# A change to a kernel

A Trainium2 kernel in raw Bass for eight cores. Each change is traced through the code before it is run; then its result is given, and at the end why.

## The inputs

From the reference program:

~~~python
kernel_name = 'mk_seq_postln_d1_jaxref_1024_d42590'
def setup_inputs(seed: int = 0):
    np.random.seed(seed)
    _w = jnp.asarray
    def _L0_attn_setup():
        import jax, jax.numpy as jnp
        import numpy as np
        NUM_HEADS = 16
        NEG = -1000000000.0
        def _split_heads(t, h):
            *lead, s, hd = t.shape
            return jnp.swapaxes(t.reshape(*lead, s, h, hd // h), -3, -2)
        key = jax.random.key(seed)
        ks = jax.random.split(key, 5)
        B, S, D = (4, 2048, 1024)
        scale = 1.0 / np.sqrt(D)
        return {'x': jax.random.normal(ks[0], (B, S, D), dtype=jnp.float32), 'WQ': jax.random.normal(ks[1], (D, D), dtype=jnp.float32) * scale, 'WK': jax.random.normal(ks[2], (D, D), dtype=jnp.float32) * scale, 'WV': jax.random.normal(ks[3], (D, D), dtype=jnp.float32) * scale, 'WO': jax.random.normal(ks[4], (D, D), dtype=jnp.float32) * scale}
    _L0_attn_in = _L0_attn_setup()
    def _L0_ffn_setup():
        import jax, jax.numpy as jnp
        import numpy as np
        EPS_RMS = 1e-06
        EPS_ACT = 1e-05
        def simple_rms_norm(x):
            ms = jnp.mean(jnp.square(x), axis=-1, keepdims=True)
            return x * jax.lax.rsqrt(ms + EPS_RMS)
        def activation_quant(x):
            absmax = jnp.max(jnp.abs(jax.lax.stop_gradient(x)), axis=-1, keepdims=True)
            scale = 127.0 / jnp.clip(absmax, EPS_ACT, None)
            q = jnp.clip(jnp.round(x * scale), -128.0, 127.0) / scale
            return x + jax.lax.stop_gradient(q - x)
        key = jax.random.key(seed)
        k1, k2, k3 = jax.random.split(key, 3)
        B, S, D_IN, D_OUT = (8, 8192, 1024, 1024)
        x = jax.random.normal(k1, (B, S, D_IN), dtype=jnp.float32)
        w_int8 = jax.random.randint(k2, (D_OUT, D_IN), -128, 128, dtype=jnp.int32)
        weight_scale = jnp.float32(127.0 / 0.06)
        bias = jax.random.normal(k3, (D_OUT,), dtype=jnp.float32) * 0.01
        return {'x': x, 'w_int8': w_int8, 'weight_scale': weight_scale, 'bias': bias}
    _L0_ffn_in = _L0_ffn_setup()
    _d = {
        "L0_attn_x": _L0_attn_in["x"],
        "L0_attn_WQ": _L0_attn_in["WQ"],
        "L0_attn_WK": _L0_attn_in["WK"],
        "L0_attn_WV": _L0_attn_in["WV"],
        "L0_attn_WO": _L0_attn_in["WO"],
        "L0_ffn_w_int8": _L0_ffn_in["w_int8"],
        "L0_ffn_weight_scale": _L0_ffn_in["weight_scale"],
        "L0_ffn_bias": _L0_ffn_in["bias"],
    }
    _x0 = _d["L0_attn_x"]
    _d["L0_attn_x"] = jax.random.normal(jax.random.fold_in(jax.random.key(seed), 1), (16, 2048, 1024), dtype=_x0.dtype)
    del _x0
    return _d
~~~

## The kernel

This version passes the check below.

~~~python
import numpy as np
from contextlib import ExitStack
import concourse.bass as bass
import concourse.mybir as mybir
from concourse.bass_utils import run_bass_kernel_spmd
F32 = mybir.dt.float32
F16 = mybir.dt.float16
BF16 = mybir.dt.bfloat16
I32 = mybir.dt.int32
AF = mybir.ActivationFunctionType
ALU = mybir.AluOpType
AX = mybir.AxisListType
NCORE = 8
BPC = 2
S = 2048
D = 1024
EXP_SHIFT = -15.0
RNE = 1536.0
NCH = 8
NZ = 4
VS = 66
BASE = 16512
SIZES = (("wq", 16384), ("wk", 16384), ("wv", 16384), ("wo", 16384),
         ("w8", 16384), ("kt", 32768), ("vx", 33792), ("xt", 8192),
         ("qo", 16384), ("pt", 8192), ("os", 2048), ("z", 4096 * NZ),
         ("q16", 2048), ("qt8", 4096), ("bias", 4096), ("mask", 256),
         ("iot", 512), ("sm", 1024))
OFF = {}
_o = BASE
for _n, _s in SIZES:
    OFF[_n] = _o
    _o += _s
assert _o <= 229344, _o
class Filler:
    def __init__(self, name, ns, ready, pieces, done):
        self.name = name
        self.ns = ns
        self.ready = ready
        self.pieces = pieces
        self.done = done
def build_nc():
    nc = bass.Bass("TRN2", target_bir_lowering=False)
    x_h = nc.dram_tensor("x", [BPC, S, D], F32, kind="ExternalInput")
    xt_h = nc.dram_tensor("xt", [BPC, D, S], F32, kind="ExternalInput")
    wq_h = nc.dram_tensor("wqt", [D, D], F32, kind="ExternalInput")
    wk_h = nc.dram_tensor("wkt", [D, D], F32, kind="ExternalInput")
    wv_h = nc.dram_tensor("wvt", [D, D], F32, kind="ExternalInput")
    wo_h = nc.dram_tensor("wot", [D, D], F32, kind="ExternalInput")
    w8_h = nc.dram_tensor("w8t", [D, D], I32, kind="ExternalInput")
    ws_h = nc.dram_tensor("wsc", [1, 1], F32, kind="ExternalInput")
    bias_h = nc.dram_tensor("bias", [1, D], F32, kind="ExternalInput")
    y_h = nc.dram_tensor("y", [BPC, S, D], F32, kind="ExternalOutput")
    with ExitStack() as ctx:
        e = ctx.enter_context
        def at(name, shape, dtype, key, skip=0):
            return nc.alloc_sbuf_tensor_at(name, shape, dtype,
                                           offset=OFF[key] + skip)
        WQ = at("WQ", [128, 8192], BF16, "wq")
        WK = at("WK", [128, 8192], BF16, "wk")
        WV = at("WV", [128, 8192], BF16, "wv")
        WO = at("WO", [128, 8192], BF16, "wo")
        W8 = at("W8", [128, 8192], BF16, "w8")
        KT = at("KT", [128, 16384], BF16, "kt")
        VX = at("VX", [128, 16 * 16 * VS], BF16, "vx")
        XT0 = at("XT0", [128, 4096], BF16, "vx", 12 * 16 * VS * 2)
        XT1 = at("XT1", [128, 4096], BF16, "xt")
        QO = at("QO", [128, 8192], BF16, "qo")
        PT = at("PT", [128, 4096], BF16, "pt")
        OS = at("OS", [128, 1024], BF16, "os")
        Z = at("Z", [128, NZ * 1024], F32, "z")
        Q16 = at("Q16", [128, 1024], F16, "q16")
        QB = at("QB", [128, 1024], BF16, "q16")
        O6 = at("O6", [128, 1024], BF16, "q16")
        QT8 = at("QT8", [128, 2048], BF16, "qt8")
        BIAS = at("BIAS", [128, 1024], F32, "bias")
        MASK = at("MASK", [128, 128], BF16, "mask")
        IOT = at("IOT", [128, 128], I32, "iot")
        SM = at("SM", [128, 256], F32, "sm")
        EB = SM[:, 160:161]
        WS127 = SM[:, 161:162]
        WSB = SM[:, 162:163]
        NHALF = SM[:, 164:166]
        RINV = SM[:, 168:184]
        ps = e(nc.psum_tensor("ps", [128, 4096], F32))
        sem = {k: e(nc.semaphore("sem_" + k)) for k in
               ("t", "v", "s", "m", "x0a", "x0b", "xt", "xv", "wo", "w8", "cb", "bi")}
        for j in range(4):
            sem["wk%d" % j] = e(nc.semaphore("sem_wk%d" % j))
            sem["wq%d" % j] = e(nc.semaphore("sem_wq%d" % j))
        for j in range(2):
            sem["wv%d" % j] = e(nc.semaphore("sem_wv%d" % j))
        for j in range(8):
            sem["ot%d" % j] = e(nc.semaphore("sem_ot%d" % j))
        sem["tr"] = e(nc.semaphore("sem_tr"))
        for j in range(NZ):
            sem["xl%d" % j] = e(nc.semaphore("sem_xl%d" % j))
            sem["ys%d" % j] = e(nc.semaphore("sem_ys%d" % j))
        block = e(nc.Block())
        ops = {k: [] for k in ("t", "v", "s", "g", "y")}
        count = {k: 0 for k in sem}
        known = {k: {} for k in ops}
        def emit(engine, fn):
            ops[engine].append(fn)
        def bump(key, n=1):
            count[key] += n
            return (key, count[key])
        def wait(engine, *toks):
            for key, val in toks:
                if known[engine].get(key, 0) >= val:
                    continue
                known[engine][key] = val
                emit(engine, lambda eng, s=sem[key], val=val:
                     eng.wait_ge(s, val))
        def ap(t, off, *dims):
            return bass.AP(t, off, [list(d) for d in dims])
        def wslice(w_h, W, c0, c1, key):
            def f(eng):
                src = ap(w_h, c0, (D, 128), (128 * D, 8), (1, c1 - c0))
                dst = ap(W, c0, (8192, 128), (1024, 8), (1, c1 - c0))
                eng.dma_start(dst, src).then_inc(sem[key], 16)
            emit("g", f)
            return bump(key, 16)
        def xt_load(dst_t, g, k0, k1, key):
            b, qc = g // 4, g % 4
            def f(eng):
                src = ap(xt_h, b * D * S + k0 * 128 * S + qc * 512,
                         (S, 128), (128 * S, k1 - k0), (1, 512))
                dst = ap(dst_t, k0 * 512, (4096, 128), (512, k1 - k0),
                         (1, 512))
                eng.dma_start(dst, src).then_inc(sem[key], 16)
            emit("g", f)
            return bump(key, 16)
        tok_xt = {}
        tok_w = {}
        x0a = xt_load(XT0, 0, 0, 4, "x0a")
        tok_w["k", 0] = wslice(wk_h, WK, 0, 256, "wk0")
        x0b = xt_load(XT0, 0, 4, 8, "x0b")
        tok_w["q", 0] = wslice(wq_h, WQ, 0, 256, "wq0")
        tok_xt[0] = (x0a, x0b)
        for j in range(1, 4):
            tok_w["k", j] = wslice(wk_h, WK, 256 * j, 256 * j + 256,
                                   "wk%d" % j)
            tok_w["q", j] = wslice(wq_h, WQ, 256 * j, 256 * j + 256,
                                   "wq%d" % j)
        for j in range(2):
            tok_w["v", j] = wslice(wv_h, WV, 512 * j, 512 * j + 512,
                                   "wv%d" % j)
        tok_xt[1] = (xt_load(XT1, 1, 0, 8, "xt"),)
        tok_w["o"] = wslice(wo_h, WO, 0, 1024, "wo")
        tok_w["8"] = wslice(w8_h, W8, 0, 1024, "w8")
        def f(eng):
            eng.iota(IOT[:, :], [[1, 128]],
                     channel_multiplier=-1).then_inc(sem["m"], 1)
        emit("g", f)
        tok_iota = bump("m")
        def f(eng):
            eng.dma_start(WSB, ap(ws_h, 0, (0, 128), (1, 1))
                          ).then_inc(sem["cb"], 16)
        emit("y", f)
        tok_cb = bump("cb", 16)
        def f(eng):
            eng.memset(EB, EXP_SHIFT)
            eng.memset(NHALF, -0.5)
            eng.memset(ap(VX, 64, (256 * VS, 128), (VS, 12 * 16), (1, 1)),
                       1.0).then_inc(sem["v"], 1)
        emit("v", f)
        tok_const = bump("v")
        wait("v", tok_cb, tok_iota)
        def f(eng):
            eng.tensor_single_scalar(MASK[:, :], IOT[:, :], 0.0, ALU.is_ge)
            eng.tensor_scalar(WS127, WSB, 1.0 / 127.0, None,
                              ALU.mult).then_inc(sem["v"], 1)
        consts_fn = f
        ops["v"], vhead = [], ops["v"]
        st = {"now": 0.0, "debt": 0.0, "evac": 0, "open": None, "dve": 0.0,
              "hold": 0.0}
        timed = []
        bg = []
        def later(ns, fn):
            timed.append((st["now"] + ns, len(timed), fn))
        def spend(ns):
            st["now"] += ns
            while True:
                due = [x for x in timed if x[0] <= st["now"]]
                if not due:
                    break
                x = min(due)
                timed.remove(x)
                x[2]()
            while (bg and st["now"] >= st["hold"]
                   and (st["dve"] <= st["now"] or len(bg) > 12)):
                cost, fn = bg.pop(0)
                dve_load(cost)
                fn()
        def dve_load(ns):
            st["dve"] = max(st["dve"], st["now"] - 800.0) + ns
        bank_free = {0: (), 1: ()}
        bank_time = {0: -1.0, 1: -1.0}
        main = []
        def bank_of(n):
            return ps[:, 3072 + n * 512:3072 + n * 512 + 512]
        def take(lst):
            for k, fl in enumerate(lst):
                if fl.ready():
                    return lst.pop(k)
            return None
        def open_bank(fl):
            held = st["open"][1] if st["open"] is not None else None
            n = min((k for k in (0, 1) if k != held),
                    key=lambda k: bank_time[k])
            wait("t", *bank_free[n])
            return [fl, n, list(fl.pieces(n))]
        def issue(cur):
            fl, n, pieces = cur
            ns, fn = pieces.pop(0)
            fn()
            st["now"] += ns
            if not pieces:
                bank_free[n] = (fl.done(n),)
                bank_time[n] = st["now"]
                if cur is st["open"]:
                    st["open"] = None
            spend(0.0)
            return ns
        def step():
            if st["open"] is None:
                fl = take(main)
                if fl is None:
                    return 0.0
                st["open"] = open_bank(fl)
            return issue(st["open"])
        def fill(budget):
            st["debt"] += budget
            while st["debt"] > 200.0:
                ns = step()
                if ns == 0.0:
                    st["debt"] = 0.0
                    break
                st["debt"] -= ns
        def left():
            n = sum(fl.ns for fl in main)
            if st["open"] is not None:
                n += sum(p[0] for p in st["open"][2])
            return n
        def force(name):
            if st["open"] is not None and st["open"][0].name == name:
                while st["open"] is not None:
                    step()
            for fl in main:
                if fl.name == name:
                    main.remove(fl)
                    cur = open_bank(fl)
                    while cur[2]:
                        issue(cur)
                    return
        def eight(n, lhs, rhs, toks):
            out = bank_of(n)
            def piece(p):
                def go():
                    if p == 0:
                        wait("t", *toks())
                    def f(eng):
                        for kk in (2 * p, 2 * p + 1):
                            mm = eng.matmul(out, lhs(kk), rhs(kk),
                                            start=(kk == 0), stop=(kk == 7),
                                            skip_group_check=True)
                        if p == 3:
                            mm.then_inc(sem["t"], 1)
                    emit("t", f)
                    if p == 3:
                        bump("t")
                return go
            return [(432.0, piece(p)) for p in range(4)]
        def t_tok():
            return ("t", count["t"])
        def evac_engine(g):
            qc = g % 4
            st["evac"] += 1
            i = st["evac"]
            if g < 0:
                return "s" if i % 2 else "v"
            if qc == 0:
                return "s"
            if qc == 1:
                return "s" if i % 2 else "v"
            return "v"
        def copy_out(engine, dst, src, key):
            if engine == "s":
                emit("s", lambda eng: eng.copy(dst, src).then_inc(
                    sem["s"], 1))
            else:
                dve_load(750.0)
                emit("v", lambda eng: eng.tensor_copy(dst, src).then_inc(
                    sem["v"], 1))
            return bump(engine)
        tok_q, tok_k, tok_v = {}, {}, {}
        state = {"g": -1}
        in_v = (0, 2, 5)
        def xt_of(g):
            return XT0 if g in in_v else XT1
        def proj_filler(which, g, i):
            W = WQ if which == "q" else WK
            X = xt_of(g)
            def pieces(n):
                return eight(
                    n,
                    lambda kk: W[:, kk * 1024 + i * 128:
                                 kk * 1024 + i * 128 + 128],
                    lambda kk: X[:, kk * 512:kk * 512 + 512],
                    lambda: (tok_w[which, i // 2],) + tok_xt[g])
            def done(n):
                en = evac_engine(state["g"])
                if which == "q":
                    sl = (g * 8 + i) % 16
                    dst = QO[:, sl * 512:sl * 512 + 512]
                else:
                    c0 = i * 2048 + (g % 4) * 512
                    dst = KT[:, c0:c0 + 512]
                wait(en, t_tok())
                tok = copy_out(en, dst, bank_of(n), en)
                (tok_q if which == "q" else tok_k)[g, i] = tok
                proj_left[g] -= 1
                if proj_left[g] == 0:
                    later(2500.0, lambda: next_xt(g, t))
                t = t_tok()
                return tok
            def ready():
                if g not in xt_there:
                    return False
                if which == "q" and g >= 2:
                    return wo_left.get(g - 2, 8) == 0
                if which == "k" and g == 4:
                    return state["s_done"].get(3, -1) >= i
                return True
            return Filler((which, g, i), 1728.0, ready, pieces, done)
        def v_filler(g, r, dc):
            X = xt_of(g)
            def pieces(n):
                return eight(
                    n,
                    lambda kk: X[:, kk * 512 + r * 128:
                                 kk * 512 + r * 128 + 128],
                    lambda kk: WV[:, kk * 1024 + dc * 512:
                                  kk * 1024 + dc * 512 + 512],
                    lambda: (tok_w["v", dc],) + tok_xt[g])
            def done(n):
                en = evac_engine(state["g"])
                row = (g % 4) * 4 + r
                dst = ap(VX, row * 16 * VS + dc * 8 * VS, (256 * VS, 128),
                         (VS, 8), (1, 64))
                src = ap(ps, 3072 + n * 512, (4096, 128), (64, 8),
                         (1, 64))
                wait(en, t_tok())
                tok = copy_out(en, dst, src, en)
                tok_v[g, r, dc] = tok
                proj_left[g] -= 1
                t = t_tok()
                if proj_left[g] == 0:
                    later(2500.0, lambda: next_xt(g, t))
                return tok
            def ready():
                if g not in xt_there:
                    return False
                if g == 4:
                    return state["o_done"].get(3, -1) >= dc * 4 + 3
                return True
            return Filler(("v", g, r, dc), 1728.0, ready, pieces, done)
        proj_left = {g: 24 for g in range(NCH)}
        xt_there = {0, 1}
        def next_xt(g, t):
            if g in (2, 5):
                wait("v", t)
                emit("v", lambda eng: eng.memset(
                    ap(VX, 12 * 16 * VS + 64, (256 * VS, 128),
                       (VS, 4 * 16), (1, 1)), 1.0).then_inc(sem["v"], 1))
                tok_ones[g // 4] = bump("v")
            nxt = {0: 2, 1: 3, 3: 4, 4: 6, 6: 7}.get(g)
            if nxt is not None:
                wait("g", t)
                tok_xt[nxt] = (xt_load(xt_of(nxt), nxt, 0, 8,
                                       "xv" if nxt in in_v else "xt"),)
                later(12000.0, lambda: xt_there.add(nxt))
        tok_ones = {}
        def xt5_load(t):
            wait("g", t)
            tok_xt[5] = (xt_load(XT0, 5, 0, 8, "xv"),)
            later(12000.0, lambda: xt_there.add(5))
        subs = [(g, 0, 4) for g in range(NCH - 1)]
        subs += [(NCH - 1, 0, 2), (NCH - 1, 2, 1), (NCH - 1, 3, 1)]
        units = []
        for su, (g, q0, nq) in enumerate(subs):
            first_k = 4 * (g % 4) + q0
            for hp in range(8):
                if nq == 4:
                    kinds = ["d0", "d1", "d2"] + list(range(first_k))
                elif nq == 2:
                    kinds = ["e"] + list(range(0, first_k, 2))
                else:
                    kinds = ["f"] + list(range(first_k % 4, first_k, 4))
                for kd in kinds:
                    units.append((su, hp, kd))
        tok_exp, tok_pv, tok_mask = {}, {}, {}
        tok_oe, tok_ot = {}, {}
        def s_matmuls(u):
            su, hp, kd = units[u]
            g, q0, nq = subs[su]
            k0 = 4 * (g % 4) + q0
            if nq == 1:
                keys = ([k0] + list(range(k0 % 4)) if kd == "f"
                        else list(range(kd, kd + 4)))
                return [(k, j * 128, q0 * 128, 128)
                        for j, k in enumerate(keys)]
            if nq == 2:
                if kd == "e":
                    return [(k0, 0, q0 * 128, 256),
                            (k0 + 1, 256, q0 * 128 + 128, 128)]
                return [(kd, 0, q0 * 128, 256), (kd + 1, 256, q0 * 128, 256)]
            if kd == "d0":
                return [(k0, 0, 0, 512)]
            if kd == "d1":
                return [(k0 + 1, 128, 128, 384), (k0 + 3, 0, 384, 128)]
            if kd == "d2":
                return [(k0 + 2, 256, 256, 256)]
            return [(kd, 0, 0, 512)]
        def emit_s(u):
            su, hp, kd = units[u]
            g = subs[su][0]
            b = g // 4
            if u >= 2:
                st["now"] = max(st["now"], exp_end[u - 2] + 100.0)
            force(("q", g, hp))
            force(("k", g, hp))
            mm = s_matmuls(u)
            wait("t", tok_q[g, hp],
                 *[tok_k[b * 4 + k // 4, hp] for k, _, _, _ in mm])
            if u >= 2:
                wait("t", tok_exp[u - 2])
            else:
                wait("t", tok_const)
            sl = (g * 8 + hp) % 16
            def f(eng):
                for k, c0, q0, n in mm:
                    for s_ in range(2):
                        p0 = 64 * s_
                        last = eng.matmul(
                            ps[:, (u % 2) * 1024 + s_ * 512 + c0:
                               (u % 2) * 1024 + s_ * 512 + c0 + n],
                            KT[p0:p0 + 64, hp * 2048 + k * 128:
                               hp * 2048 + k * 128 + 128],
                            QO[p0:p0 + 64, sl * 512 + q0:
                               sl * 512 + q0 + n],
                            start=True, stop=True, skip_group_check=True)
                last.then_inc(sem["t"], 1)
            emit("t", f)
            tok = bump("t")
            if u + 1 == len(units) or units[u + 1][1] != hp:
                state["s_done"][su] = hp
            wait("s", tok)
            if u >= 4:
                wait("s", tok_pv[u - 4])
            elif u == 0:
                wait("s", tok_const)
            pt0 = (u % 4) * 1024
            s0 = (u % 2) * 1024
            if kd in ("d2", "e", "f"):
                c0, nc_ = {"d2": (256, 256), "e": (0, 384),
                           "f": (0, 128 * len(mm))}[kd]
                dst = ap(PT, pt0 + c0, (4096, 128), (512, 2), (1, nc_))
                src = ap(ps, s0 + c0, (4096, 128), (512, 2), (1, nc_))
            else:
                dst = PT[:, pt0:pt0 + 1024]
                src = ps[:, s0:s0 + 1024]
            emit("s", lambda eng: eng.activation(
                dst, src, AF.Exp, bias=EB, scale=0.125
            ).then_inc(sem["s"], 1))
            tok_exp[u] = bump("s")
            cols = sum(n for _, _, _, n in mm)
            exp_end[u] = (max(exp_end.get(u - 1, 0.0), st["now"] + 600.0)
                          + 60.0 + 1.97 * cols)
            if kd in ("d0", "d1", "d2", "e", "f"):
                wait("g", tok_exp[u], tok_consts2[0])
                m0, step_, nb = {"d0": (0, 128, 1), "d1": (0, 128, 2),
                                 "d2": (256, 128, 1), "e": (0, 256, 2),
                                 "f": (0, 128, 1)}[kd]
                blk = ap(PT, pt0 + m0, (4096, 128), (512, 2), (step_, nb),
                         (1, 128))
                msk = ap(MASK, 0, (128, 128), (0, 2), (0, nb), (1, 128))
                emit("g", lambda eng: eng.tensor_tensor(
                    blk, blk, msk, ALU.mult).then_inc(sem["m"], 1))
                tok_mask[u] = bump("m")
            spend(100.0 + 216.0)
        def pv_lists(u):
            su, hp, kd = units[u]
            g, q0, nq = subs[su]
            k0 = 4 * (g % 4) + q0
            if kd == "e":
                return [(k0, 1, 128)], [(k0, 0, 0), (k0 + 1, 1, 256)]
            if nq == 1:
                if kd == "f":
                    return ([(k, 0, 128 + k * 128) for k in range(k0 % 4)],
                            [(k0, 0, 0)])
                return [(kd + j, 0, j * 128) for j in range(4)], []
            if nq == 2:
                return [(kd + j, q, j * 256 + q * 128)
                        for j in range(2) for q in range(2)], []
            if kd == "d0":
                return [(k0, q, q * 128) for q in (1, 2, 3)], [(k0, 0, 0)]
            if kd == "d1":
                return ([(k0 + 1, 2, 256), (k0 + 1, 3, 384)],
                        [(k0 + 1, 1, 128), (k0 + 3, 3, 0)])
            if kd == "d2":
                return [(k0 + 2, 3, 384)], [(k0 + 2, 2, 256)]
            return [(kd, q, q * 128) for q in range(4)], []
        pv_count = {}
        exp_end = {}
        def o_place(su, hp):
            nq = subs[su][2]
            if nq == 4:
                return 2048, 512, False
            return 2048 + ((su * 8 + hp) % 2) * 512, nq * 65, True
        def emit_pv(u, items, last_of_unit):
            su, hp, kd = units[u]
            g, q0, nq = subs[su]
            b = g // 4
            if not items:
                return
            n0 = pv_count.get((su, hp), 0)
            pv_count[su, hp] = n0 + len(items)
            first_k = 4 * (g % 4) + q0
            total = first_k * nq + nq * (nq + 1) // 2
            i = su * 8 + hp
            if n0 == 0 and i:
                back = 2 if nq < 4 and subs[(i - 2) // 8][2] < 4 else 1
                wait("t", tok_oe[(i - back) // 8, (i - back) % 8])
            o_at, o_head, one = o_place(su, hp)
            wait("t", tok_exp[u])
            for k, _, _ in items:
                key = (b * 4 + k // 4, k % 4, hp // 4)
                force(("v",) + key)
                wait("t", tok_v[key])
                if k >= 12:
                    wait("t", tok_ones[b])
            pt0 = (u % 4) * 1024
            items = list(items)
            def f(eng):
                for j, (k, q, c0) in enumerate(items):
                    for s_ in range(2):
                        h = hp * 2 + s_
                        last = eng.matmul(
                            ps[:, o_at + s_ * o_head + q * 65:
                               o_at + s_ * o_head + q * 65 + 65],
                            PT[:, pt0 + s_ * 512 + c0:
                               pt0 + s_ * 512 + c0 + 128],
                            VX[:, (k * 16 + h) * VS:(k * 16 + h) * VS + 65],
                            start=(n0 + j == 0 and not (one and s_)),
                            stop=(n0 + j == total - 1
                                  and not (one and not s_)),
                            skip_group_check=True)
                last.then_inc(sem["t"], 1)
            emit("t", f)
            tok = bump("t")
            if last_of_unit:
                tok_pv[u] = tok
            if pv_count[su, hp] == total:
                st["hold"] = 0.0
                o_out(su, hp)
            elif total - pv_count[su, hp] <= 4:
                st["hold"] = st["now"] + 2000.0
            spend(60.0 * len(items))
        def o_out(su, hp):
            g, q0, nq = subs[su]
            i = su * 8 + hp
            state["o_done"][su] = hp
            if (g, hp) == (3, 7):
                pv_end = t_tok()
                later(2000.0, lambda: xt5_load(pv_end))
            wait("v", t_tok())
            if su:
                wait("v", tok_ot[(i - 2) // 8, (i - 2) % 8])
            out, o_row, o0 = OS, 1024, (i % 2) * 512
            if su == 0 and i >= 2:
                out, o_row, o0 = ((O6, 1024, (i - 2) * 512) if i < 4 else
                                  (QT8, 2048, (i - 4) * 512))
            r0 = 168 + (i % 2) * 8
            o_at, o_head, _ = o_place(su, hp)
            def f(eng):
                eng.reciprocal(ap(SM, r0, (256, 128), (4, 2), (1, nq)),
                               ap(ps, o_at + 64, (4096, 128), (o_head, 2),
                                  (65, nq)))
                eng.drain()
                eng.tensor_tensor(
                    ap(out, o0, (o_row, 128), (64, 2), (128, nq), (1, 64)),
                    ap(ps, o_at, (4096, 128), (o_head, 2), (65, nq), (1, 64)),
                    ap(SM, r0, (256, 128), (4, 2), (1, nq), (0, 64)),
                    ALU.mult).then_inc(sem["v"], 1)
            emit("v", f)
            dve_load(350.0 + 160.0 * nq)
            tok_oe[su, hp] = bump("v")
            wait("y", tok_oe[su, hp])
            c0 = ((g * 8 + hp) % 16) * 512 + q0 * 128
            key = "ot%d" % (i % 2 if i >= 8 else i)
            emit("y", lambda eng: eng.dma_start_transpose(
                ap(QO, c0, (8192, 128), (128, nq), (1, 128)),
                out[:, o0:o0 + nq * 128]).then_inc(sem[key], 16))
            tok_ot[su, hp] = bump(key, 16)
            if hp == 7:
                later(5500.0 if su < len(subs) - 1 else 3800.0, lambda: state["ot_all"].add(su))
        tok_x, tok_store, tok_sm, tok_q16, tok_qt8 = {}, {}, {}, {}, {}
        tok_sm2, tok_out = {}, {}
        tflag = {"qt8": set(), "resid": set()}
        wo_left = {}
        def zt(n, c0=0, c1=1024):
            z0 = (n % NZ) * 1024
            return Z[:, z0 + c0:z0 + c1]
        def sm(n, c0, c1):
            s0 = (n % 4) * 40
            return SM[:, s0 + c0:s0 + c1]
        def rows(t_h, n, c0=0, c1=D):
            g, r = n // 4, n % 4
            return ap(t_h, (g // 4) * S * D + ((g % 4) * 512 + r * 128) * D
                      + c0, (D, 128), (1, c1 - c0))
        def x_load(n):
            if n >= 4 * NCH:
                return
            if n >= NZ:
                wait("y", tok_store[n - NZ])
            key = "xl%d" % (n % NZ)
            emit("y", lambda eng: eng.dma_start(
                zt(n), rows(x_h, n)).then_inc(sem[key], 16))
            tok_x[n] = bump(key, 16)
        def wo_filler(n, dc):
            g, r = n // 4, n % 4
            su = g if g < NCH - 1 else g + max(0, r - 1)
            def pieces(m):
                return eight(
                    m,
                    lambda kk: QO[:, ((g * 8 + kk) % 16) * 512 + r * 128:
                                  ((g * 8 + kk) % 16) * 512 + r * 128 + 128],
                    lambda kk: WO[:, kk * 1024 + dc * 512:
                                  kk * 1024 + dc * 512 + 512],
                    lambda: (tok_w["o"],) + tuple(tok_ot[su, h]
                                                  for h in range(8)))
            def done(m):
                wo_left[g] = wo_left.get(g, 8) - 1
                wait("v", t_tok(), tok_x[n])
                dve_load(750.0)
                z = zt(n, dc * 512, dc * 512 + 512)
                emit("v", lambda eng: eng.scalar_tensor_tensor(
                    z, bank_of(m), 1.0, z, ALU.mult, ALU.add
                ).then_inc(sem["v"], 1))
                tok = bump("v")
                z_half(n, dc)
                if dc == 1:
                    z_stats(n)
                return tok
            return Filler(("wo", n, dc), 1728.0,
                          lambda: su in state["ot_all"] and n in tok_x,
                          pieces, done)
        def z_half(n, j):
            z = zt(n, j * 512, j * 512 + 512)
            def stats(eng):
                eng.drain()
                eng.bn_stats(sm(n, 16 + 6 * j, 22 + 6 * j), z)
            def high(eng):
                eng.tensor_reduce(sm(n, 2 + j, 3 + j), z, AX.X, ALU.max)
            def low(eng):
                eng.tensor_reduce(sm(n, 4 + j, 5 + j), z, AX.X, ALU.min)
            for f in (stats, high, low):
                bg.append((690.0, lambda f=f: emit("v", f)))
        def z_stats(n):
            def col(j):
                return sm(n, j, j + 1)
            def f(eng):
                eng.drain()
                eng.bn_aggr(sm(n, 0, 2), sm(n, 16, 28))
                eng.tensor_tensor(col(2), col(2), col(3), ALU.max)
                eng.tensor_tensor(col(4), col(4), col(5), ALU.min)
                eng.drain()
                eng.tensor_scalar(col(30), col(1), 1e-5, None, ALU.add)
                eng.tensor_scalar(col(31), col(1), 1.0 + 1e-6, 1e-11,
                                  ALU.mult, ALU.add)
                eng.tensor_scalar(col(12), col(0), -1.0, None, ALU.mult)
                eng.tensor_scalar(col(8), col(2), col(0), None,
                                  ALU.subtract)
                eng.tensor_scalar(col(4), col(4), col(0), -1.0,
                                  ALU.subtract, ALU.mult)
                eng.drain()
                eng.tensor_tensor(col(9), col(8), col(4),
                                  ALU.max).then_inc(sem["v"], 1)
            def go():
                emit("v", f)
                wait("g", bump("v"))
                emit("g", lambda eng: eng.tensor_tensor(
                    sm(n, 6, 8), sm(n, 30, 32), NHALF, ALU.pow).then_inc(
                        sem["m"], 1))
                tok = bump("m")
                later(1500.0, lambda: bg.insert(0, (1200.0,
                                                    lambda: scales(n, tok))))
            bg.append((1200.0, go))
        def scales(n, tok):
            def col(j):
                return sm(n, j, j + 1)
            wait("v", tok)
            def f(eng):
                eng.tensor_scalar(col(10), col(9), col(7), 1e-5,
                                  ALU.mult, ALU.max)
                eng.drain()
                eng.reciprocal(col(11), col(10))
                eng.tensor_scalar(col(15), col(10), WS127, None, ALU.mult)
                eng.drain()
                eng.tensor_scalar(col(13), col(11), col(7), 127.0,
                                  ALU.mult, ALU.mult)
                eng.drain()
                eng.tensor_scalar(col(14), col(13), col(12), RNE,
                                  ALU.mult, ALU.add).then_inc(sem["v"], 1)
            emit("v", f)
            tok_sm[n] = bump("v")
            later(1500.0, lambda: quant(n))
        def quant(n):
            if n and n - 1 not in tok_qt8:
                later(300.0, lambda: quant(n))
                return
            if state["g"] % 4 == 3:
                bg.insert(0, (1000.0, lambda: quant_v(n)))
                return
            wait("s", tok_sm[n])
            if n:
                wait("s", tok_qt8[n - 1])
            emit("s", lambda eng: eng.activation(
                Q16[:, :], zt(n), AF.Identity, bias=sm(n, 14, 15),
                scale=sm(n, 13, 14)).then_inc(sem["s"], 1))
            tok_q16[n] = bump("s")
            quantized(n, 2200.0)
        def quant_v(n):
            if n:
                wait("v", tok_qt8[n - 1])
            def f(eng):
                eng.drain()
                eng.tensor_scalar(
                    Q16[:, :], zt(n), sm(n, 13, 14), sm(n, 14, 15), ALU.mult,
                    ALU.add).then_inc(sem["v"], 1)
            emit("v", f)
            tok_q16[n] = bump("v")
            quantized(n, 0.0)
        def quantized(n, ns):
            def integers():
                wait("v", tok_q16[n])
                emit("v", lambda eng: eng.tensor_scalar(
                    QB[:, :], Q16[:, :], -RNE, None, ALU.add).then_inc(
                        sem["v"], 1))
                turn(n, bump("v"))
            later(ns, lambda: bg.insert(0, (400.0, integers)))
            def resid(j):
                wait("v", tok_q16[n], tok_bias)
                z = zt(n, j * 512, j * 512 + 512)
                emit("v", lambda eng: eng.scalar_tensor_tensor(
                    z, z, sm(n, 6, 7), BIAS[:, j * 512:j * 512 + 512],
                    ALU.mult, ALU.add))
                if j == 1:
                    tflag["resid"].add(n)
            def queue_resid():
                bg.append((750.0, lambda: resid(0)))
                bg.append((750.0, lambda: resid(1)))
            later(ns + 300.0, queue_resid)
        def turn(n, tok):
            if n >= 2 and n - 2 not in tok_ffn:
                later(300.0, lambda: turn(n, tok))
                return
            wait("y", tok)
            if n >= 2:
                wait("y", tok_ffn[n - 2])
            t0 = (n % 2) * 1024
            emit("y", lambda eng: eng.dma_start_transpose(
                ap(QT8, t0, (2048, 128), (128, 8), (1, 128)),
                QB[:, :]).then_inc(sem["tr"], 16))
            tok_qt8[n] = bump("tr", 16)
            later(4000.0, lambda: tflag["qt8"].add(n))
        tok_ffn = {}
        def ffn_filler(n, dc):
            def pieces(m):
                return eight(
                    m,
                    lambda kk: QT8[:, (n % 2) * 1024 + kk * 128:
                                   (n % 2) * 1024 + kk * 128 + 128],
                    lambda kk: W8[:, kk * 1024 + dc * 512:
                                  kk * 1024 + dc * 512 + 512],
                    lambda: (tok_w["8"], tok_qt8[n]))
            def done(m):
                if dc == 1:
                    tok_ffn[n] = t_tok()
                wait("v", t_tok(), tok_sm[n])
                dve_load(800.0)
                z = zt(n, dc * 512, dc * 512 + 512)
                def f(eng):
                    if dc == 0:
                        eng.drain()
                    eng.scalar_tensor_tensor(
                        z, bank_of(m), sm(n, 15, 16), z, ALU.mult, ALU.add
                    ).then_inc(sem["v"], 1)
                emit("v", f)
                tok = bump("v")
                y_half(n, dc)
                if dc == 1:
                    y_stats(n)
                return tok
            return Filler(("ffn", n, dc), 1728.0,
                          lambda: n in tflag["qt8"] and n in tflag["resid"],
                          pieces, done)
        def y_half(n, j):
            def f(eng):
                eng.drain()
                eng.bn_stats(sm(n, 16 + 6 * j, 22 + 6 * j),
                             zt(n, j * 512, j * 512 + 512))
            bg.append((690.0, lambda: emit("v", f)))
        def y_stats(n):
            def f(eng):
                eng.drain()
                eng.bn_aggr(sm(n, 28, 30), sm(n, 16, 28))
                eng.drain()
                eng.tensor_scalar(sm(n, 30, 31), sm(n, 29, 30), 1e-5, None,
                                  ALU.add).then_inc(sem["v"], 1)
            def go():
                emit("v", f)
                on_act = state["g"] % 4 <= 1
                wait("g", bump("v"))
                def power(eng):
                    i = eng.tensor_tensor(sm(n, 31, 32), sm(n, 30, 31),
                                          SM[:, 164:165], ALU.pow)
                    if on_act:
                        eng.drain()
                        i = eng.tensor_scalar(
                            sm(n, 32, 33), sm(n, 28, 29), sm(n, 31, 32),
                            -1.0, ALU.mult, ALU.mult)
                    i.then_inc(sem["m"], 1)
                emit("g", power)
                tok_sm2[n] = bump("m")
                later(1800.0, lambda: out(n, on_act))
            bg.append((700.0, go))
        def out(n, on_act):
            if n == 4 * NCH - 1:
                wait("s", tok_sm2[n])
                emit("s", lambda eng: eng.activation(
                    zt(n, 0, 512), zt(n, 0, 512), AF.Identity,
                    bias=sm(n, 32, 33), scale=sm(n, 31, 32)).then_inc(
                        sem["s"], 1))
                t0 = bump("s")
                wait("v", tok_sm2[n])
                emit("v", lambda eng: eng.tensor_scalar(
                    zt(n, 512, 1024), zt(n, 512, 1024), sm(n, 28, 29),
                    sm(n, 31, 32), ALU.subtract, ALU.mult).then_inc(
                        sem["v"], 1))
                store(n, bump("v"), 512, 1024)
                store(n, t0, 0, 512)
            elif on_act:
                wait("s", tok_sm2[n])
                emit("s", lambda eng: eng.activation(
                    zt(n), zt(n), AF.Identity, bias=sm(n, 32, 33),
                    scale=sm(n, 31, 32)).then_inc(sem["s"], 1))
                store(n, bump("s"))
            else:
                def go():
                    wait("v", tok_sm2[n])
                    emit("v", lambda eng: eng.tensor_scalar(
                        zt(n), zt(n), sm(n, 28, 29), sm(n, 31, 32),
                        ALU.subtract, ALU.mult).then_inc(sem["v"], 1))
                    store(n, bump("v"))
                bg.append((900.0, go))
        def store(n, tok, c0=0, c1=1024):
            wait("y", tok)
            key = "ys%d" % (n % NZ)
            emit("y", lambda eng: eng.dma_start(
                rows(y_h, n, c0, c1), zt(n, c0, c1)).then_inc(sem[key], 16))
            tok_store[n] = bump(key, 16)
            later(4000.0, lambda: x_load(n + NZ))
        state["s_done"], state["o_done"] = {}, {}
        state["ot_all"] = set()
        tok_consts2 = [None]
        ops["v"] = vhead
        emit("v", consts_fn)
        tok_consts2[0] = bump("v")
        for i in range(8):
            main.append(proj_filler("k", 0, i))
            main.append(proj_filler("q", 0, i))
        for dc in range(2):
            for r in range(4):
                main.append(v_filler(0, r, dc))
        while main or st["open"]:
            step()
        wait("y", t_tok())
        for n in range(NZ):
            x_load(n)
        emit("y", lambda eng: eng.dma_start(
            BIAS[:, :], ap(bias_h, 0, (0, 128), (1, 1024))
        ).then_inc(sem["bi"], 16))
        tok_bias = bump("bi", 16)
        def chunk_list(g):
            P = [4 * (g - 1) + r for r in range(4)]
            wo = [[wo_filler(n, dc) for dc in range(2)] for n in P] \
                if g else [[]] * 4
            ff = [[ffn_filler(n, dc) for dc in range(2)] for n in P] \
                if g else [[]] * 4
            if g + 1 < NCH:
                k = [[proj_filler("k", g + 1, i)] for i in range(8)]
                q = [[proj_filler("q", g + 1, i)] for i in range(8)]
                v = [[v_filler(g + 1, r, dc)] for dc in range(2)
                     for r in range(4)]
            else:
                k = q = v = [[]] * 8
            late = []
            if g == 3:
                order = [wo[0], wo[1], k[0], ff[0], wo[2], k[1],
                         ff[1], wo[3], k[2], q[0], ff[2],
                         q[1], k[3], q[2], ff[3], v[0], v[1], q[3],
                         v[2], v[3]]
                late = [v[4], v[5], v[6], v[7], k[4], q[4], k[5], q[5],
                        k[6], q[6], k[7], q[7]]
            else:
                order = [wo[0], wo[1], k[0], k[1], k[2], k[3], ff[0],
                         wo[2], k[4], k[5], ff[1], k[6], wo[3], k[7],
                         v[0], ff[2], v[1], v[2], v[3], ff[3],
                         v[4], v[5], v[6], v[7], q[0], q[1], q[2], q[3]]
                late = [q[4], q[5], q[6], q[7]]
                if g == NCH - 1:
                    order = [wo[0], wo[1], ff[0], wo[2], ff[1], wo[3],
                             ff[2], ff[3]]
                if g == NCH - 2:
                    order = [wo[0], wo[1], wo[2]] + order[2:7] + order[8:]
                if g == 2:
                    order, late = order + late, []
            return sum(order, []), sum(late, [])
        def behind(tiles):
            fl = [wo_filler(n, dc) for n in tiles for dc in range(2)]
            fl += [ffn_filler(n, dc) for n in tiles for dc in range(2)]
            return fl
        carry = []
        pairs = {}
        for p in range(len(units) // 2):
            pairs.setdefault(subs[units[2 * p][0]][0], []).append(p)
        npair = len(units) // 2
        def pv_pair(p, gap, between=None):
            if p < 0:
                gap()
                if between is not None:
                    between()
                gap()
                return
            c, d = 2 * p, 2 * p + 1
            cu, cm = pv_lists(c)
            du, dm = pv_lists(d)
            emit_pv(c, cu, not cm)
            if units[c][:2] != units[d][:2]:
                if cm:
                    wait("t", tok_mask[c])
                    emit_pv(c, cm, True)
                gap()
                if between is not None:
                    between()
                emit_pv(d, du, not dm)
            else:
                gap()
                if between is not None:
                    between()
                emit_pv(d, du, not dm)
                if cm:
                    wait("t", tok_mask[c])
                    emit_pv(c, cm, True)
            if dm:
                wait("t", tok_mask[d])
                emit_pv(d, dm, True)
            gap()
        for g in range(NCH):
            state["g"] = g
            mine, late = chunk_list(g)
            if g == NCH - 1:
                mine += carry
                carry = []
                tiles = [4 * g, 4 * g + 1, 4 * g + 2]
                mine += behind(tiles)
            main.extend(carry)
            main.extend(mine)
            carry = late
            gaps = [2 * len(pairs[g])]
            def gap():
                ns = left() / max(1, gaps[0])
                if g == NCH - 1:
                    ns = min(ns, 600.0)
                fill(ns)
                gaps[0] -= 1
            for p in pairs[g]:
                emit_s(2 * p)
                if g % 4 == 3:
                    pv_pair(p - 1, gap, lambda p=p: emit_s(2 * p + 1))
                else:
                    emit_s(2 * p + 1)
                    pv_pair(p - 1, gap)
        state["g"] = NCH
        def gap():
            fill(1728.0)
        pv_pair(npair - 1, gap)
        main.extend(behind([4 * NCH - 1]))
        idle = [0]
        def warm():
            if idle[0] == 0:
                wait("t", tok_exp[len(units) - 1], tok_exp[len(units) - 2])
            idle[0] += 1
            emit("t", lambda eng: eng.matmul(
                ps[:, 0:512], WO[:, 0:128], WO[:, 0:512], start=True,
                stop=True, skip_group_check=True))
        while main or st["open"] or timed or bg:
            if step() == 0.0:
                if main and idle[0] < (12 if len(main) > 2 else 57):
                    warm()
                    spend(216.0)
                else:
                    spend(100.0)
        for n in range(4 * NCH - NZ, 4 * NCH):
            wait("y", tok_store[n])
        @block.tensor
        def _(eng):
            for fn in ops["t"]:
                fn(eng)
        @block.vector
        def _(eng):
            for fn in ops["v"]:
                fn(eng)
        @block.scalar
        def _(eng):
            for fn in ops["s"]:
                fn(eng)
        @block.gpsimd
        def _(eng):
            for fn in ops["g"]:
                fn(eng)
        @block.sync
        def _(eng):
            for fn in ops["y"]:
                fn(eng)
    return nc
_NC_CACHE = None
def kernel(L0_attn_x, L0_attn_WQ, L0_attn_WK, L0_attn_WV, L0_attn_WO,
           L0_ffn_w_int8, L0_ffn_weight_scale, L0_ffn_bias):
    global _NC_CACHE
    x = np.ascontiguousarray(np.asarray(L0_attn_x, dtype=np.float32))
    xt = np.ascontiguousarray(np.swapaxes(x, 1, 2))
    wqt = np.ascontiguousarray(np.asarray(L0_attn_WQ, np.float32).T)
    wkt = np.ascontiguousarray(np.asarray(L0_attn_WK, np.float32).T)
    wvt = np.ascontiguousarray(np.asarray(L0_attn_WV, np.float32).T)
    wot = np.ascontiguousarray(np.asarray(L0_attn_WO, np.float32).T)
    w8t = np.ascontiguousarray(np.asarray(L0_ffn_w_int8, np.int32).T)
    wsc = np.asarray(L0_ffn_weight_scale, np.float32).reshape(1, 1)
    bias = np.asarray(L0_ffn_bias, np.float32).reshape(1, D)
    if _NC_CACHE is None:
        _NC_CACHE = build_nc()
    nc = _NC_CACHE
    in_maps = []
    for c in range(NCORE):
        in_maps.append({
            "x": np.ascontiguousarray(x[c * BPC:(c + 1) * BPC]),
            "xt": np.ascontiguousarray(xt[c * BPC:(c + 1) * BPC]),
            "wqt": wqt, "wkt": wkt, "wvt": wvt, "wot": wot,
            "w8t": w8t, "wsc": wsc, "bias": bias,
        })
    res = run_bass_kernel_spmd(nc, in_maps, core_ids=list(range(NCORE)))
    out = np.concatenate([np.asarray(r["y"]) for r in res.results], axis=0)
    return np.ascontiguousarray(out.astype(np.float32))
~~~

## The check

Each version is built for the chip and then run in the instruction-level simulator with its race detector on. The run must end, and the outputs must be finite and agree with the reference within bounds. A version can fail by a data race, a semaphore race, a deadlock, NaN or inf, wrong values, a read of memory that it has not written, or a refusal by the build. The simulator fills memory that was never written with NaN and refuses most reads of bytes that still belong to an earlier tile.

## Change 1, to the kernel above

~~~diff
--- before.py
+++ after.py
@@ -400,7 +400,7 @@
                 for kd in kinds:
                     units.append((su, hp, kd))
         tok_exp, tok_pv, tok_mask = {}, {}, {}
-        tok_oe, tok_ot = {}, {}
+        tok_oa, tok_oe, tok_ot = {}, {}, {}
         def s_matmuls(u):
             su, hp, kd = units[u]
             g, q0, nq = subs[su]
@@ -529,9 +529,11 @@
             first_k = 4 * (g % 4) + q0
             total = first_k * nq + nq * (nq + 1) // 2
             i = su * 8 + hp
+            before = None
             if n0 == 0 and i:
                 back = 2 if nq < 4 and subs[(i - 2) // 8][2] < 4 else 1
-                wait("t", tok_oe[(i - back) // 8, (i - back) % 8])
+                before = ((i - back) // 8, (i - back) % 8)
+                wait("t", tok_oa[before])
             o_at, o_head, one = o_place(su, hp)
             wait("t", tok_exp[u])
             for k, _, _ in items:
@@ -542,9 +544,9 @@
                     wait("t", tok_ones[b])
             pt0 = (u % 4) * 1024
             items = list(items)
-            def f(eng):
-                for j, (k, q, c0) in enumerate(items):
-                    for s_ in range(2):
+            def head(s_):
+                def f(eng):
+                    for j, (k, q, c0) in enumerate(items):
                         h = hp * 2 + s_
                         last = eng.matmul(
                             ps[:, o_at + s_ * o_head + q * 65:
@@ -556,8 +558,13 @@
                             stop=(n0 + j == total - 1
                                   and not (one and not s_)),
                             skip_group_check=True)
-                last.then_inc(sem["t"], 1)
-            emit("t", f)
+                    if s_ == 1:
+                        last.then_inc(sem["t"], 1)
+                return f
+            emit("t", head(0))
+            if before is not None:
+                wait("t", tok_oe[before])
+            emit("t", head(1))
             tok = bump("t")
             if last_of_unit:
                 tok_pv[u] = tok
@@ -588,13 +595,17 @@
                                ap(ps, o_at + 64, (4096, 128), (o_head, 2),
                                   (65, nq)))
                 eng.drain()
-                eng.tensor_tensor(
-                    ap(out, o0, (o_row, 128), (64, 2), (128, nq), (1, 64)),
-                    ap(ps, o_at, (4096, 128), (o_head, 2), (65, nq), (1, 64)),
-                    ap(SM, r0, (256, 128), (4, 2), (1, nq), (0, 64)),
-                    ALU.mult).then_inc(sem["v"], 1)
+                for s_ in range(2):
+                    eng.tensor_tensor(
+                        ap(out, o0 + s_ * 64, (o_row, 128), (128, nq),
+                           (1, 64)),
+                        ap(ps, o_at + s_ * o_head, (4096, 128), (65, nq),
+                           (1, 64)),
+                        ap(SM, r0 + s_ * 4, (256, 128), (1, nq), (0, 64)),
+                        ALU.mult).then_inc(sem["v"], 1)
             emit("v", f)
             dve_load(350.0 + 160.0 * nq)
+            tok_oa[su, hp] = bump("v")
             tok_oe[su, hp] = bump("v")
             wait("y", tok_oe[su, hp])
             c0 = ((g * 8 + hp) % 16) * 512 + q0 * 128
~~~

### Trace

1. Hunks.
- Hunk 1: adds the dict `tok_oa`.
- Hunk 2: in `emit_pv`, the first group of a (su, hp) now waits on `tok_oa[before]` instead of `tok_oe`; touches sem "v" on the PE queue, PSUM columns 2048..3071 (banks 4, 5).
- Hunks 3 and 4: the PV matmuls go head-major; `head(0)`, then `wait("t", tok_oe[before])`, then `head(1)`; the "t" increment sits on the last `s_ == 1` matmul.
- Hunk 5: in `o_out`, one `tensor_tensor` becomes two, one per head, each `then_inc(sem["v"], 1)`; two `bump("v")` calls; touches `ps`, `SM`, `OS`/`O6`/`QT8`.

2. Semaphore counts. `o_out` issues two increments of "v" and calls `bump("v")` twice: `tok_oa` = N+1 (head 0 multiply), `tok_oe` = N+2 (head 1 multiply). No other "v" instruction is emitted between `emit("v", f)` and the bumps; `dve_load` only changes `st["dve"]`. In `emit_pv`, one increment of "t" (`if s_ == 1`) matches one `bump("t")`. The Trainium skill, page "TensorE: Matmul & The Clock Gate", says matmuls start and end in program order, so the increment on the last head 1 matmul covers head 0. Counts agree on both semaphores.

3. New access patterns. For su=1, hp=0: i=8, `o0`=0, `r0`=168, `o_at`=2048, `o_head`=512, nq=4.
- Output s_=0: `OS` columns 0+128q+0..63; s_=1: 64+128q+0..63, highest 511. The old pattern (64,2),(128,nq),(1,64) names the same set.
- PSUM input s_=0: 2048+65q+0..63, up to 2306 (bank 4); s_=1: 2560..2818 (bank 5).
- `SM` input s_=0: 168..171; s_=1: 172..175. The reciprocal writes (4,2),(1,nq) from `r0`, so 168..175, and `eng.drain()` stands between it and both multiplies.
One PSUM input, one SBUF input, SBUF bf16 output, dim 0 steps 1024, 4096, 256: each one row. The two outputs are disjoint, so the second multiply needs nothing from the first. The transpose waits `wait("y", tok_oe[su, hp])`, the second increment. The arithmetic is unchanged.

4. nq=4 groups (su 0..6). `o_place` gives 2048, 512, False: head 0 in bank 4, head 1 in bank 5. `back`=1 always. Take i=1 (su=0, hp=1), `before`=(0,0). Can `head(0)` disturb what the Vector engine still reads? It writes only bank 4, after `tok_oa[0,0]`. Readers of bank 4 in `o_out(0,0)` are the reciprocal (2048+64+65q) and the s_=0 multiply. The reciprocal ends at the drain, before that multiply; the multiply's completion is `tok_oa`. After `tok_oa` only the s_=1 multiply remains, on bank 5. `head(1)` writes bank 5 after `wait("t", tok_oe[before])`. The same holds for the middle i=28 and for i=55. For i=0, `before` stays None, as there is no earlier group.

5. Start flags in head-major order, nq=4. `start=(n0 + j == 0 and not (one and s_))`. For "d0" of su=0: items (0,1),(0,2),(0,3); head 0 j=0 starts bank 4, j=1,2 find cleared bits and overwrite; head 1 does likewise in bank 5. Each bank sees its own matmuls in the same order as before, since the interleave only mixed two banks.

6. Start flags with `one`=True. The Trainium skill, page "PSUM — Partial Sum Buffer", warns that a second first-matmul flag in a bank clears the bits of an open group, and that later groups on disjoint columns overwrite where bits are clear. For su=7 (nq=2, `o_head`=130), first call: items [(12,1,128)]; head 0 starts the bank, writes `o_at`+65..129; head 1, `start` False, writes `o_at`+195..259 with clear bits. For su=8 (q0=2, k0=14, kd "f"): items k=0,1; head 0 j=0 starts, j=1 adds, at `o_at`+0..64; head 1 j=0 overwrites at 65..129, j=1 adds. The only start is still the first matmul issued. `stop` stays on the last head 1 matmul. Values hold.

7. Waits inside the small subs. i=58 (su=7, hp=2): `subs[(58-2)//8]` = `subs[7]`, nq=2, so `back`=2, `before`=(7,0). Both use bank 4 (`(i % 2) * 512`=0). `head(0)` waits only `tok_oa[7,0]`. The s_=1 multiply of (7,0) may still be reading bank 4 at 2048+130+65q+0..63 = 2178..2241 and 2243..2306. `head(0)` with item (12,1,128) writes 2048+65..2048+129 = 2113..2177, with `start=True`. The bytes are disjoint, the bank is the same.

8. The transition, i=56 (su=7, hp=0): `subs[54//8]` = `subs[6]`, nq=4, so `back`=1, `before`=(6,7). `head(0)` writes bank 4 after `tok_oa[6,7]`; the pending read is bank 5. Clean. `head(1)` then waits `tok_oe[6,7]`.
i=57 (su=7, hp=1): `subs[55//8]` = `subs[6]`, nq=4, `back`=1, `before`=(7,0). It writes bank 5, whose last reader is the s_=1 multiply of (6,7), already waited on by PE at i=56. The pending read of (7,0) is in bank 4. Clean. So i=58 is the first exposed group.

9. Does another PE wait on "v" at or above `tok_oe[7,0]` come before `head(0)` of i=58? At i=57, step 8 gives `before`=(7,0), and its first call emits `wait("t", tok_oe[before])` between the heads. PE therefore already knows `tok_oe[7,0]` when i=58 begins. Step 7 and the end of step 8 are corrected: i=58 is covered.

10. Next, i=59 (su=7, hp=3): `subs[57//8]` = `subs[7]`, `back`=2, `before`=(7,1), bank 5. PE has waited `tok_oe[7,0]` (i=57, 58) and now `tok_oa[7,1]` = `tok_oe[7,1]` − 1. `head(0)` writes 2560+65..129 = 2625..2689 with `start=True`; the s_=1 multiply of (7,1) reads 2690..2753 and 2755..2818. Same bank 5, all four quadrants. The other waits before `head(0)` are `tok_exp[u]` on "s", `tok_v[key]` and `tok_ones[b]`, both emitted long before `o_out(7,1)`. `tok_exp[u]` follows "t" tokens.

11. Can fillers close it? `open_bank` does `wait("t", *bank_free[n])`, and for wo/ffn fillers in g=7 that token is on "v". If a filler evacuated after `o_out(7,1)` has its bank reopened before i=59's first call, PE is ordered by chance. Each (7, hp) has 7 units, and `gap()` adds at most 600 ns to the debt, at most two 432 ns pieces; fillers also need `ready()`. The window between `o_out(i-2)` and the first call of i spans one group, long enough for some reopenings, but not guaranteed. The exposure repeats for i=59..79: 21 groups. For su=8 and 9 each group has 4 units, and the fillers ready there are few, as `behind` tiles need `ot_all`. Coverage of all 21 is unlikely. For su=8, head 0 writes `o_at`+0..64 while the pending read is `o_at`+65..128.

12. The PSUM page cited in step 6 says two engines on one bank and quadrant collide even at disjoint columns, and that guards go by bank, not address. A TensorE write with `start` against an unordered Vector read fits that case. No read bytes are overwritten, so the values would be right if only addresses were tracked.

13. Deadlock. The new mid-group wait names a token whose `o_out` was emitted earlier; it is the wait the group held before, moved later. No cycle arises.

14. Weighing. Counts, patterns and flags hold; the nq=4 groups are ordered by `tok_oa` and `tok_oe` per bank. In the single-bank groups from i=59, `head(0)` writes the bank that the s_=1 multiply of group i−2 may still read, with only accidental filler waits to order them. Whether the detector flags disjoint columns of one bank is the open point; bank conflicts count as races. The forecast is a data race on PSUM bank 4 or 5 in the last chunk.

Verdict before the run: it fails with a data race (chance of passing: 27 in 100).

### Result

The version failed with a data race.

~~~text
PsumBankConflict: PSUM bank conflict (core 0): PE WRITE(ps) and the earlier DVE READ(ps) both use PSUM bank 4, partitions 0-31, and nothing orders them: the earlier instruction is DVE instruction #1072 and engine PE is only synchronized with DVE instructions through #1071.
Prior Instruction I-11974 : DVE TensorTensor out=[dt.bfloat16@OS_54_set+64:[[1024, 128], [128, 2], [1, 64]]] in=[dt.float32@ps_set+2178:[[4096, 128], [65, 2], [1, 64]], dt.float32@SM_63_set+172:[[256, 128], [1, 2], [0, 64]]] op=AluOpType.mult  update:S[sem_v]++1
Current Instruction I-8301 :  PE Matmult out=[dt.float32@ps_set+2113:[[4096, 128], [1, 65]]] in=[dt.bfloat16@VX_49_set+13200:[[16896, 128], [1, 65]], dt.bfloat16@PT_53_set+128:[[4096, 128], [1, 128]]] start_tensor_calc=True stop_tensor_calc=False tile_size=(128, 128) tile_position=(0, 0) 
~~~

## Trying a fix

Step 10's fault, met at i=60: VX 13200 = 200 × 66 gives k=12, h=8. `head(0)` writes bank 4 from 2113; #1072, reading 2178 and `SM` 172, is (7,2)'s second multiply. `tok_oa` covers only #1071. Single-bank groups need `tok_oe` first; nq=4 groups may keep `tok_oa`.

~~~diff
--- before.py
+++ after.py
@@ -534,5 +534,5 @@
                 back = 2 if nq < 4 and subs[(i - 2) // 8][2] < 4 else 1
                 before = ((i - back) // 8, (i - back) % 8)
-                wait("t", tok_oa[before])
+                wait("t", (tok_oe if nq < 4 else tok_oa)[before])
             o_at, o_head, one = o_place(su, hp)
             wait("t", tok_exp[u])
~~~

Every group of su 7, 8 and 9 again waits for both multiplies before `head(0)`, as the kernel did before the change. The nq=4 groups keep the split: head 0 in bank 4 after `tok_oa`, head 1 in bank 5 after `tok_oe`. No count or space changes, and the earlier wait names an increment already emitted. The reported instruction lies past all nq=4 groups of the PE queue, so a hidden fault would most plausibly be in the small groups' values. Chance of passing: 93 in 100.

The patched version passed the check.

The run confirms that waiting for `tok_oe` before `head(0)` clears the conflict in the last chunk; the patched version was not run on a chip. The patch cures the fault, and nq=4 keeps the split. "Single-bank groups need `tok_oe` first" is too wide: i=56 and 57 need only `tok_oa`, since the remaining read lies in the other bank. That overlap is given up. No other place needs mending.

## Why change 1 failed

The deciding rule is that two engines must be ordered per PSUM bank and quadrant, even at disjoint columns; it comes from the Trainium skill, page "PSUM — Partial Sum Buffer". Before the change one multiply read both heads, and its token preceded every PV matmul of the new group. On a chip, overlap in time would bring error 1004 and wrong reads; how often they overlap was not run.

The trace in hindsight. Steps 10 to 12 decided it.

Step 7's "may still be reading bank 4" and step 8's "i=58 is the first exposed group" are false, as step 9 corrected: PE waits for `tok_oe[7,0]` at i=57. Step 11's "pending read is `o_at`+65..128" holds for su=8 from i=66; at i=64 and 65 the previous user of the bank is a su=7 group, so the read is `o_at`+130..193 and 195..258.

The report concerns i=60 in bank 4. Step 10's i=59 in bank 5 was likely covered by an incidental wait, which is a guess, as was step 11's filler coverage. Step 14's doubt is settled: the detector flags disjoint columns of one bank.

To carry over. When one PSUM evacuation is split into per-head instructions so that matmuls can start on the first token, check for every layout that `o_place` can return whether the remaining read lies in the bank being written. If it does, and both accesses touch the same quadrant, as they do here, a wait must cover the last reader of that bank, whatever the columns.
